# A change to a kernel

A Trainium2 kernel in Tile for eight cores. Each change is traced through the code before it is run; then its result is given, and at the end why.

## The inputs

From the reference program:

~~~python
kernel_name = 'mk_prb_d1_jaxref_r8_49486a'
~~~

The reference program's inputs, by name, type and shape, before any split over the cores:

~~~text
L0_attn_hidden_states: bfloat16 [2, 1024, 512]
L0_attn_up_w: bfloat16 [128, 512]
L0_attn_gate_w: bfloat16 [128, 512]
L0_attn_local_point: bfloat16 [128]
L0_attn_local_approx_output: bfloat16 [512, 128]
L0_attn_fuse_weight: bfloat16 [512, 128, 6]
L0_attn_discount_factor: bfloat16 [6]
L0_attn_ffn_gate_w: bfloat16 [1248, 512]
L0_attn_ffn_up_w: bfloat16 [1248, 512]
L0_attn_ffn_down_w: bfloat16 [512, 1248]
L0_ffn_w_gate: bfloat16 [1376, 512]
L0_ffn_w_up: bfloat16 [1376, 512]
L0_ffn_w_down: bfloat16 [512, 1376]
L0_ffn_s_gate: bfloat16 [1]
L0_ffn_s_up: bfloat16 [1]
L0_ffn_s_down: bfloat16 [1]
~~~

## The kernel

This version passes the check below.

~~~python
import math
from contextlib import ExitStack
import concourse.bass as bass
import concourse.masks as masks
from concourse import mybir
from concourse.libnrt import PhysicalAddress, get_dma_mask_from_physical, logical_to_physical_core_id
AX = ("core_a", "core_b", "hbm")
BF = mybir.dt.bfloat16
F32 = mybir.dt.float32
I16 = mybir.dt.int16
A = mybir.AluOpType
ACTF = mybir.ActivationFunctionType
XAX = mybir.AxisListType.X
ET = mybir.EngineType
H = 512
KT = 4
F1 = 1248
F2 = 1376
CH = 344
S7 = math.sqrt(7.0)
EPS = 1e-5
GROUP = [list(range(8))]
def input_shard_spec():
    return {"L0_attn_hidden_states": (None, AX, None)}
def kernel(tc, ins, outs):
    nc = tc.nc
    out = outs[0]
    x_d = ins["L0_attn_hidden_states"]
    V, S, G, P = nc.vector, nc.scalar, nc.gpsimd, nc.tensor
    def after(later, earlier):
        tc.add_manual_dep(
            later.ins, earlier.ins.name,
            mybir.DependencyInfo(mybir.DependencyClass.Sync, mybir.DependencyReason.DATA),
            reason="order",
        )
    with ExitStack() as es:
        wp = es.enter_context(tc.sbuf_pool(name="wp", bufs=1))
        sp = es.enter_context(tc.sbuf_pool(name="sp", bufs=1))
        rot = es.enter_context(tc.sbuf_pool(name="rot", bufs=3))
        tip = es.enter_context(tc.sbuf_pool(name="tip", bufs=2))
        work = es.enter_context(tc.psum_pool(name="work", bufs=4))
        accp = es.enter_context(tc.psum_pool(name="accp", bufs=2))
        d2p = es.enter_context(tc.psum_pool(name="d2p", bufs=2))
        es.enter_context(tc.manual_schedule(engines={ET.PE, ET.Activation, ET.DVE, ET.SP, ET.Pool}))
        def wt(shape, dt, name):
            return wp.tile(shape, dt, name=name)
        def st(shape, name, dt=F32):
            return sp.tile(shape, dt, name=name)
        SH = F2 * H // 8
        SHF = SH // 128
        xb = wt([128, 2, H], BF, "xb")
        shard = wt([128, 3, SHF], BF, "shard")
        gnat = wt([128, H], BF, "gnat")
        unat = wt([128, H], BF, "unat")
        lnat = wt([128, 4, 128], BF, "lnat")
        fnat = wt([128, 4, 768], BF, "fnat")
        nc.sync.dma_start(out=xb[:], in_=x_d.rearrange("t p h -> p t h"))
        def load_shard(eng, pid, i, k):
            eng.dma_start(
                out=shard[:, i, :],
                in_=ins[k][:, :].flatten()[bass.ds(pid * SH, SH)].rearrange("(p f) -> p f", p=128),
            )
        pid_a = S.partition_id()
        pid_s = nc.sync.partition_id()
        load_shard(nc.scalar, pid_a, 0, "L0_ffn_w_gate")
        load_shard(nc.scalar, pid_a, 1, "L0_ffn_w_up")
        load_shard(nc.sync, pid_s, 2, "L0_ffn_w_down")
        nc.sync.dma_start(out=gnat[:], in_=ins["L0_attn_gate_w"][:, :])
        nc.sync.dma_start(out=unat[:], in_=ins["L0_attn_up_w"][:, :])
        nc.sync.dma_start(
            out=lnat[:], in_=ins["L0_attn_local_approx_output"].rearrange("(p a) s -> p a s", a=4)
        )
        f_src = ins["L0_attn_fuse_weight"].rearrange("(p a) s g -> p a (s g)", a=4)
        nc.sync.dma_start(out=fnat[:, 0:2, :], in_=f_src[:, 0:2, :])
        sc3 = st([128, 3], "sc3", BF)
        for i, k in enumerate(("L0_ffn_s_gate", "L0_ffn_s_up", "L0_ffn_s_down")):
            nc.sync.dma_start(out=sc3[:, i : i + 1], in_=ins[k][:].partition_broadcast(128))
        wz = wt([128, 512], BF, "wz")
        V.memset(wz[:].bitcast(F32), 0.0)
        ones = st([128, 128], "ones")
        V.memset(ones[:], 1.0)
        tb = st([128, 2], "tb")
        S.activation(tb[:, 0:1], ones[:, 0:1], ACTF.Silu)
        ident = st([128, 128], "ident", BF)
        masks.make_identity(nc, ident[:])
        mhalf = st([128, 2], "mhalf")
        G.memset(mhalf[:], -0.5)
        ecst = st([128, 6], "ecst")
        G.memset(ecst[:], math.e)
        lp = st([128, 1], "lp", BF)
        disc = st([128, 6], "disc", BF)
        G.dma_start(out=disc[:], in_=ins["L0_attn_discount_factor"][:].partition_broadcast(128))
        G.dma_start(out=lp[:], in_=ins["L0_attn_local_point"].rearrange("(p o) -> p o", o=1))
        warm = work.tile([128, 512], F32, name="warm", tag="w")
        for i in range(11):
            P.matmul(warm[:], lhsT=wz[:, 0:128], rhs=wz[:], start=True, stop=True)
        allp = st([128, 8, 4], "allp")
        with tc.collective(replica_groups=GROUP, shared_outs=[allp[:]], sems=1) as cc:
            stt = st([128, 2, 6], "stt")
            mv = st([128, 2, 2], "mv")
            ve = st([128, 2], "ve")
            nm = st([128, 2], "nm")
            rstd = st([128, 2], "rstd")
            rm = st([128, 6], "rm")
            cm = st([128, 6], "cm")
            lpf = st([128, 1], "lpf")
            for t in range(2):
                V.bn_stats(out=stt[:, t, :], in_=xb[:, t, :])
            for t in range(2):
                V.bn_aggr(out=mv[:, t, :], in_=stt[:, t, :])
            V.tensor_scalar(rm[:, 0:1], disc[:, 0:1], -1.0, None, A.mult)
            V.tensor_scalar(ve[:], mv[:, :, 1], EPS, None, A.add)
            V.tensor_tensor(rm[:, 1:6], disc[:, 0:5], disc[:, 1:6], A.subtract)
            V.tensor_scalar(nm[:], mv[:, :, 0], -1.0, None, A.mult)
            V.tensor_copy(lpf[:], lp[:])
            G.tensor_tensor(rstd[:], ve[:], mhalf[:], A.pow)
            junk = wt([128, H], BF, "junk")
            junk2 = wt([128, SHF], BF, "junk2")
            part = st([128, 4], "part")
            sa = st([128, 2], "sa")
            S.activation(junk2[:], shard[:, 0, :], ACTF.Abs, accum_out=part[:, 0:1])
            V.tensor_reduce(part[:, 1:2], shard[:, 1, :], XAX, A.add, apply_absolute_value=True)
            S.activation(junk2[:, 0:500], shard[:, 2, 0:500], ACTF.Abs, accum_out=part[:, 2:3])
            psum = V.tensor_reduce(part[:, 3:4], shard[:, 2, 500:SHF], XAX, A.add, apply_absolute_value=True)
            after(nc.sync.dma_start(out=fnat[:, 2:4, :], in_=f_src[:, 2:4, :]), psum)
            cc.remote_dma_broadcast_einops(allp[:], part[:], remote_sem=cc.sems[0], repeat="R p f -> S p R f")
            cc.wait_inc(cc.sems[0], 16, acquire=[allp[:]])
        G.tensor_tensor(cm[:], ecst[:], rm[:], A.pow)
        def ptile():
            return work.tile([128, KT, 128], BF, name="pt", tag="w")
        xn = wt([128, 2, H], BF, "xn")
        xnT = wt([128, KT, 256], BF, "xnT")
        for t in range(2):
            V.tensor_scalar(xn[:, t, :], xb[:, t, :], mv[:, t, 0:1], rstd[:, t : t + 1], A.subtract, A.mult)
        gtT = wt([128, KT, 128], BF, "gtT")
        upT = wt([128, KT, 128], BF, "upT")
        fT = wt([128, 6, H], BF, "fT")
        laoT = wt([128, H], BF, "laoT")
        fv = fnat[:].rearrange("p a (s g) -> p a g s", g=6)
        def fuse_tr(g):
            pt = ptile()
            for a in range(4):
                P.transpose(pt[:, a, :], lnat[:, a, :] if g < 0 else fv[:, a, g, :], ident[:])
            dst = laoT[:] if g < 0 else fT[:, g, :]
            S.copy(dst.rearrange("s (p a) -> s a p", a=4), pt[:])
        for src, dst in ((gnat, gtT), (unat, upT)):
            pt = ptile()
            for k in range(KT):
                P.transpose(pt[:, k, :], src[:, 128 * k : 128 * k + 128], ident[:])
            S.copy(dst[:], pt[:])
        for t in range(2):
            S.activation(junk[:], xb[:, t, :], ACTF.Abs, bias=nm[:, t : t + 1], accum_out=sa[:, t : t + 1])
        for t in range(2):
            pt = ptile()
            for k in range(KT):
                P.transpose(pt[:, k, :], xn[:, t, 128 * k : 128 * k + 128], ident[:])
            V.tensor_copy(xnT[:, :, 128 * t : 128 * t + 128], pt[:])
        fuse_tr(-1)
        ga = work.tile([128, 512], F32, name="ga", tag="w")
        for k in range(KT):
            P.matmul(ga[:, 0:256], lhsT=gtT[:, k, :], rhs=xnT[:, k, :], start=k == 0, stop=k == KT - 1)
        for k in range(KT):
            P.matmul(ga[:, 256:512], lhsT=upT[:, k, :], rhs=xnT[:, k, :], start=k == 0, stop=k == KT - 1)
        psw = work.tile([128, 32], F32, name="psw", tag="w")
        P.matmul(psw[:], lhsT=ones[:], rhs=allp[:].rearrange("p r c -> p (r c)"), start=True, stop=True)
        beta = st([128, 2], "beta")
        qsx = st([128, 2], "qsx")
        V.scalar_tensor_tensor(beta[:], sa[:], 1.0 / H, rstd[:], A.mult, A.mult)
        V.tensor_scalar(qsx[:], beta[:], EPS, None, A.add)
        tot = st([128, 4], "tot")
        V.tensor_reduce(tot[:], psw[:].rearrange("p (r c) -> p c r", c=4), XAX, A.add)
        V.reciprocal(qsx[:], qsx[:])
        f1g = wt([128, KT, F1], BF, "f1g")
        f1u = wt([128, KT, F1], BF, "f1u")
        f1d = wt([128, 10, H], BF, "f1d")
        f2g = wt([128, KT, F2], BF, "f2g")
        f2u = wt([128, KT, F2], BF, "f2u")
        f2d = wt([128, 11, H], BF, "f2d")
        qb = wt([128, 2, 1408], BF, "qb")
        qT = wt([128, 2, 11, 128], BF, "qT")
        T = nc.sync.dma_start_transpose
        for w, k in ((f2g, "L0_ffn_w_gate"), (f2u, "L0_ffn_w_up")):
            for a, b in ((0, 688), (688, 1376)):
                T(out=w[:, :, a:b], in_=ins[k][a:b, :])
        for a, b in ((0, 640), (640, 1248)):
            for w, k in ((f1g, "L0_attn_ffn_gate_w"), (f1u, "L0_attn_ffn_up_w")):
                T(out=w[:, :, a:b], in_=ins[k][a:b, :])
        for a, b in ((0, 5), (5, 10)):
            T(out=f2d[:, a:b, :], in_=ins["L0_ffn_w_down"][:, 128 * a : 128 * b])
        T(out=f2d[:, 10:11, :], in_=ins["L0_ffn_w_down"][:, F2 - 128 : F2])
        dl = wt([128, 256], F32, "dl")
        dk = wt([128, 256], F32, "dk")
        dk1 = wt([128, 256], F32, "dk1")
        tm = wt([128, 7, 256], BF, "tm")
        xqi = wt([128, 2, H], I16, "xqi")
        xq = wt([128, 2, H], BF, "xq")
        xqT = wt([128, KT, 256], BF, "xqT")
        wm = st([128, 3], "wm")
        rs = st([128, 3], "rs")
        gcuc = st([128, 2, 2], "gcuc")
        gc, uc = gcuc[:, 0, :], gcuc[:, 1, :]
        auc = st([128, 2], "auc")
        def xqa(t):
            V.tensor_scalar(xqi[:, t, :], xb[:, t, :], mv[:, t, 0:1], qsx[:, t : t + 1], A.subtract, A.mult)
        def xqb(t):
            V.tensor_scalar(xq[:, t, :], xqi[:, t, :], -8.0, 7.0, A.max, A.min)
        def power(m):
            V.scalar_tensor_tensor(
                tm[:, m + 1, :], tm[:, m, :], cm[:, m : m + 1], (dk if m == 4 else dl)[:], A.mult, A.mult
            )
        S.copy(tm[:, 0, :], ga[:, 256:512])
        V.scalar_tensor_tensor(qsx[:], qsx[:], S7, rstd[:], A.mult, A.mult)
        V.tensor_tensor(tot[:, 2:3], tot[:, 2:3], tot[:, 3:4], A.add)
        V.tensor_scalar(dl[:], ga[:, 0:256], lpf[:], None, A.subtract)
        V.tensor_scalar(wm[:], tot[:, 0:3], 1.0 / (F2 * H), None, A.mult)
        G.tensor_scalar(dk1[:], dl[:], -2.5, None, A.is_ge)
        G.tensor_tensor(dk[:], dk1[:], dl[:], A.mult)
        G.tensor_scalar(dk1[:], dl[:], 2.5, None, A.is_le)
        G.tensor_tensor(dk[:], dk1[:], dk[:], A.mult)
        xqa(0)
        V.tensor_scalar(rs[:], wm[:], EPS, None, A.add)
        power(0)
        V.reciprocal(rs[:], rs[:])
        xqa(1)
        power(1)
        V.tensor_tensor(wm[:], wm[:], sc3[:], A.mult)
        xqb(0)
        power(2)
        xqb(1)
        power(3)
        V.tensor_scalar(gc, beta[:], wm[:, 0:1], None, A.mult)
        V.tensor_scalar(uc, beta[:], wm[:, 1:2], None, A.mult)
        power(4)
        V.scalar_tensor_tensor(auc[:], uc, -1.0, uc, A.mult, A.max)
        power(5)
        for m in range(3):
            fuse_tr(m)
        for t in range(2):
            pt = ptile()
            for k in range(KT):
                P.transpose(pt[:, k, :], xq[:, t, 128 * k : 128 * k + 128], ident[:])
            S.copy(xqT[:, :, 128 * t : 128 * t + 128], pt[:])
        for m in range(3, 6):
            fuse_tr(m)
        acc = [accp.tile([128, H], F32, name="acc%d" % t, tag="acc") for t in range(2)]
        d2 = [d2p.tile([128, H], F32, name="d2_%d" % t, tag="d2") for t in range(2)]
        def attn(t, g0=0, g1=7, lo=0, hi=512):
            for g in range(g0, g1):
                w = laoT[:, lo:hi] if g == 0 else fT[:, g - 1, lo:hi]
                P.matmul(acc[t][:, lo:hi], lhsT=tm[:, g, 128 * t : 128 * t + 128], rhs=w, start=g == 0, stop=g == 6)
        def ternA(w, i, act=False):
            n = w.shape[1] * w.shape[2]
            tmp = tip.tile([128, 2560], I16, name="ti")
            tv = tmp[:, 0:n].rearrange("p (a b) -> p a b", a=w.shape[1])
            if act:
                S.activation(tv, w, ACTF.Copy, scale=rs[:, i : i + 1])
            else:
                V.tensor_scalar(tv, w, rs[:, i : i + 1], None, A.mult)
            return tv
        def ternB(w, tv):
            V.tensor_scalar(w, tv, -1.0, 1.0, A.max, A.min)
        def tern2(w, i, c, act=(False, False)):
            ws = [w[:, :, CH * j : CH * j + CH] for j in (c, c + 1)]
            tv = [ternA(x, i, y) for x, y in zip(ws, act)]
            for x, y in zip(ws, tv):
                ternB(x, y)
        s2 = wt([128, 2, F2], F32, "s2")
        def f2mm(w, c, t):
            ps = work.tile([128, 512], F32, name="ps2", tag="w")
            for k in range(KT):
                P.matmul(
                    ps[:, 0:CH], lhsT=xqT[:, k, 128 * t : 128 * t + 128], rhs=w[:, k, CH * c : CH * c + CH],
                    start=k == 0, stop=k == KT - 1,
                )
            return ps
        for g in range(5):
            attn(0, g, g + 1)
            attn(1, g, g + 1)
        rr = {}
        def gate_relu(c):
            for t in range(2):
                ps = f2mm(f2g, c, t)
                rr[c, t] = rot.tile([128, CH], F32, name="r2", bufs=6)
                S.activation(rr[c, t][:], ps[:, 0:CH], ACTF.Relu, scale=gc[:, t : t + 1])
        def gate_sq(c, pool=False):
            for t in range(2):
                dst, r = s2[:, t, CH * c : CH * c + CH], rr[c, t]
                if pool:
                    G.tensor_tensor(dst, r[:], r[:], A.mult)
                else:
                    S.activation(dst, r[:], ACTF.Square)
        tern2(f2g, 0, 0, act=(True, False))
        gate_relu(0)
        for t in range(2):
            attn(t, 5, 7)
        tern2(f2g, 0, 2, act=(True, False))
        gate_relu(1)
        gate_sq(0)
        gate_sq(1, pool=True)
        gate_relu(2)
        gate_sq(2)
        gate_relu(3)
        gate_sq(3, pool=True)
        G.memset(qb[:, :, 1280:1312], 0.0)
        oscl = st([128, 2], "oscl")
        mx = st([128, 2, 4], "mx")
        gam = st([128, 2], "gam")
        qs = st([128, 2], "qs")
        for c in range(4):
            cs = slice(CH * c, CH * c + CH)
            if c in (0, 2):
                tern2(f2u, 1, c, act=(True, False))
            for t in range(2):
                ps = f2mm(f2u, c, t)
                V.tensor_tensor(s2[:, t, cs], ps[:, 0:CH], s2[:, t, cs], A.mult)
            for t in range(2):
                V.tensor_reduce(mx[:, t, c : c + 1], s2[:, t, cs], XAX, A.max, apply_absolute_value=True)
        V.tensor_reduce(gam[:], mx[:], XAX, A.max)
        V.tensor_tensor(gam[:], gam[:], auc[:], A.mult)
        V.tensor_scalar(qs[:], gam[:], EPS, None, A.add)
        V.reciprocal(qs[:], qs[:])
        V.scalar_tensor_tensor(qs[:], qs[:], 127.0, uc, A.mult, A.mult)
        V.tensor_scalar(oscl[:], gam[:], wm[:, 2:3], 1.0 / 127.0, A.mult, A.mult)
        qi = [rot.tile([128, F2], I16, name="qi") for t in range(2)]
        def quantA(t):
            V.tensor_scalar(qi[t][:], s2[:, t, :], qs[:, t : t + 1], None, A.mult)
        def quantB(t):
            V.tensor_scalar(qb[:, t, 0:1280], qi[t][:, 0:1280], -128.0, 127.0, A.max, A.min)
            V.tensor_scalar(qb[:, t, 1312:1408], qi[t][:, 1280:1376], -128.0, 127.0, A.max, A.min)
        accs = [wt([128, H], F32, "accs%d" % t) for t in range(2)]
        h1 = wt([128, 10, 256], BF, "h1")
        pend = {}
        for j in range(10):
            a = 128 * j if j < 9 else F1 - 128
            ps = work.tile([128, 512], F32, name="ps1", tag="w")
            for k in range(KT):
                P.matmul(ps[:, 0:256], lhsT=f1g[:, k, a : a + 128], rhs=xnT[:, k, :], start=k == 0, stop=k == KT - 1)
            for k in range(KT):
                P.matmul(ps[:, 256:512], lhsT=f1u[:, k, a : a + 128], rhs=xnT[:, k, :], start=k == 0, stop=k == KT - 1)
            sg = rot.tile([128, 256], F32, name="sg")
            S.activation(sg[:], ps[:, 0:256], ACTF.Silu)
            V.tensor_tensor(h1[:, j, :], ps[:, 256:512], sg[:], A.mult)
            if j < 4:
                (quantA, quantB)[j // 2](j % 2)
            elif j < 6:
                V.tensor_tensor(accs[j - 4][:], acc[j - 4][:], xb[:, j - 4, :], A.add)
            if j == 4:
                for t in range(2):
                    T(out=qT[:, t, :, :], in_=qb[:, t, :])
                for a, b in ((0, 5), (5, 9)):
                    T(out=f1d[:, a:b, :], in_=ins["L0_attn_ffn_down_w"][:, 128 * a : 128 * b])
                T(out=f1d[:, 9:10, :], in_=ins["L0_attn_ffn_down_w"][:, F1 - 128 : F1])
            if j == 9:
                V.memset(h1[0:32, 9, :], 0.0)
            if j == 4:
                pend[0] = ternA(f2d[:, 0:5, :], 2, act=True)
            if j == 6:
                ternB(f2d[:, 0:5, :], pend[0])
            if j == 8:
                pend[1] = ternA(f2d[:, 5:10, :], 2)
                pend[2] = ternA(f2d[:, 10:11, :], 2)
        ternB(f2d[:, 5:10, :], pend[1])
        ternB(f2d[:, 10:11, :], pend[2])
        pieces = [(0, 0, 256), (0, 256, 512), (1, 0, 256), (1, 256, 512)]
        ev = []
        for i, (t, lo, hi) in enumerate(pieces):
            e = wt([128, 8, hi - lo], BF, "ev%d" % i)
            G.memset(e[:, 1:8, :].bitcast(F32), 0.0)
            ev.append(e)
        def f1down(t, j0, j1, lo=0, hi=512):
            for j in range(j0, j1):
                P.matmul(
                    acc[t][:, lo:hi], lhsT=h1[:, j, 128 * t : 128 * t + 128], rhs=f1d[:, j, lo:hi],
                    start=j == 0, stop=j == 9,
                )
        def ffn2down(t, j0, j1):
            for j in range(j0, j1):
                P.matmul(d2[t][:], lhsT=qT[:, t, j, :], rhs=f2d[:, j, :], start=j == 0, stop=j == 10)
        with tc.collective(replica_groups=GROUP, shared_outs=[e[:, 1:8, :] for e in ev], sems=len(pieces)) as cc:
            def send(i):
                e, sem = ev[i], cc.sems[i]
                for arm in tc.SwitchCoreId([ET.Pool], n=128):
                    lg = int(arm.logical)
                    r = lg % 8
                    mine = arm.pa.phys
                    def phys(rank):
                        return logical_to_physical_core_id(lg - r + rank, arm.node_id_4, trn_type="TRN2")
                    if r != 0:
                        pa = PhysicalAddress.from_phys(phys(0), node_id=arm.node_id_4)
                        cc.remote_dma(
                            e[:, r, :], e[:, 0, :], remote_sem=sem, pid=pa.pnc, routing_id=pa.rid,
                            dma_engine_mask=get_dma_mask_from_physical(mine, phys(0)),
                        )
                    else:
                        if i == 0:
                            cc.wait_entry_barrier(synchronizes=[x[:, 1:8, :] for x in ev])
                        n = sum(bin(get_dma_mask_from_physical(phys(k), mine)).count("1") for k in range(1, 8))
                        cc.wait_inc(sem, n, acquire=[e[:, 1:8, :]])
                t, lo, hi = pieces[i]
                nc.sync.dma_start(out=out[t, :, lo:hi].rearrange("(r p) f -> p r f", p=128), in_=e[:])
            def combine(t):
                V.scalar_tensor_tensor(accs[t][:], d2[t][:], oscl[:, t : t + 1], accs[t][:], A.mult, A.add)
            def finish(i):
                t, lo, hi = pieces[i]
                f1down(t, 0, 10, lo, hi)
                V.tensor_tensor(ev[i][:, 0, :], acc[t][:, lo:hi], accs[t][:, lo:hi], A.add)
                send(i)
            ffn2down(0, 0, 11)
            combine(0)
            ffn2down(1, 0, 5)
            finish(0)
            finish(1)
            ffn2down(1, 5, 11)
            combine(1)
            finish(2)
            finish(3)
~~~

## The check

Each version is built for the chip and then run in the instruction-level simulator with its race detector on. The run must end, and the outputs must be finite and agree with the reference within bounds. A version can fail by a data race, a semaphore race, a deadlock, NaN or inf, wrong values, a read of memory that it has not written, or a refusal by the build. The simulator fills memory that was never written with NaN and refuses most reads of bytes that still belong to an earlier tile. Tile gives a tile its slot at its first write; tiles of one tag take their slots in the order in which the code first writes them, while other ready work may be reordered; a deadlock over slots is found when the kernel is built.

## Change 1, to the kernel above

~~~diff
--- before.py
+++ after.py
@@ -72,9 +72,6 @@
         )
         f_src = ins["L0_attn_fuse_weight"].rearrange("(p a) s g -> p a (s g)", a=4)
         nc.sync.dma_start(out=fnat[:, 0:2, :], in_=f_src[:, 0:2, :])
-        sc3 = st([128, 3], "sc3", BF)
-        for i, k in enumerate(("L0_ffn_s_gate", "L0_ffn_s_up", "L0_ffn_s_down")):
-            nc.sync.dma_start(out=sc3[:, i : i + 1], in_=ins[k][:].partition_broadcast(128))
         wz = wt([128, 512], BF, "wz")
         V.memset(wz[:].bitcast(F32), 0.0)
         ones = st([128, 128], "ones")
@@ -94,7 +91,7 @@
         warm = work.tile([128, 512], F32, name="warm", tag="w")
         for i in range(11):
             P.matmul(warm[:], lhsT=wz[:, 0:128], rhs=wz[:], start=True, stop=True)
-        allp = st([128, 8, 4], "allp")
+        allp = st([128, 8, 5], "allp")
         with tc.collective(replica_groups=GROUP, shared_outs=[allp[:]], sems=1) as cc:
             stt = st([128, 2, 6], "stt")
             mv = st([128, 2, 2], "mv")
@@ -116,13 +113,17 @@
             G.tensor_tensor(rstd[:], ve[:], mhalf[:], A.pow)
             junk = wt([128, H], BF, "junk")
             junk2 = wt([128, SHF], BF, "junk2")
-            part = st([128, 4], "part")
+            part = st([128, 5], "part")
             sa = st([128, 2], "sa")
             S.activation(junk2[:], shard[:, 0, :], ACTF.Abs, accum_out=part[:, 0:1])
-            V.tensor_reduce(part[:, 1:2], shard[:, 1, :], XAX, A.add, apply_absolute_value=True)
             S.activation(junk2[:, 0:500], shard[:, 2, 0:500], ACTF.Abs, accum_out=part[:, 2:3])
-            psum = V.tensor_reduce(part[:, 3:4], shard[:, 2, 500:SHF], XAX, A.add, apply_absolute_value=True)
+            S.activation(junk2[:, 0:300], shard[:, 1, 0:300], ACTF.Abs, accum_out=part[:, 1:2])
+            V.tensor_reduce(part[:, 3:4], shard[:, 2, 500:SHF], XAX, A.add, apply_absolute_value=True)
+            psum = V.tensor_reduce(part[:, 4:5], shard[:, 1, 300:SHF], XAX, A.add, apply_absolute_value=True)
             after(nc.sync.dma_start(out=fnat[:, 2:4, :], in_=f_src[:, 2:4, :]), psum)
+            sc3 = st([128, 3], "sc3", BF)
+            for i, k in enumerate(("L0_ffn_s_gate", "L0_ffn_s_up", "L0_ffn_s_down")):
+                nc.sync.dma_start(out=sc3[:, i : i + 1], in_=ins[k][:].partition_broadcast(128))
             cc.remote_dma_broadcast_einops(allp[:], part[:], remote_sem=cc.sems[0], repeat="R p f -> S p R f")
             cc.wait_inc(cc.sems[0], 16, acquire=[allp[:]])
         G.tensor_tensor(cm[:], ecst[:], rm[:], A.pow)
@@ -161,15 +162,13 @@
             P.matmul(ga[:, 0:256], lhsT=gtT[:, k, :], rhs=xnT[:, k, :], start=k == 0, stop=k == KT - 1)
         for k in range(KT):
             P.matmul(ga[:, 256:512], lhsT=upT[:, k, :], rhs=xnT[:, k, :], start=k == 0, stop=k == KT - 1)
-        psw = work.tile([128, 32], F32, name="psw", tag="w")
+        psw = work.tile([128, 40], F32, name="psw", tag="w")
         P.matmul(psw[:], lhsT=ones[:], rhs=allp[:].rearrange("p r c -> p (r c)"), start=True, stop=True)
         beta = st([128, 2], "beta")
         qsx = st([128, 2], "qsx")
+        tot = st([128, 5], "tot")
         V.scalar_tensor_tensor(beta[:], sa[:], 1.0 / H, rstd[:], A.mult, A.mult)
         V.tensor_scalar(qsx[:], beta[:], EPS, None, A.add)
-        tot = st([128, 4], "tot")
-        V.tensor_reduce(tot[:], psw[:].rearrange("p (r c) -> p c r", c=4), XAX, A.add)
-        V.reciprocal(qsx[:], qsx[:])
         f1g = wt([128, KT, F1], BF, "f1g")
         f1u = wt([128, KT, F1], BF, "f1u")
         f1d = wt([128, 10, H], BF, "f1d")
@@ -179,8 +178,8 @@
         qb = wt([128, 2, 1408], BF, "qb")
         qT = wt([128, 2, 11, 128], BF, "qT")
         T = nc.sync.dma_start_transpose
-        for w, k in ((f2g, "L0_ffn_w_gate"), (f2u, "L0_ffn_w_up")):
-            for a, b in ((0, 688), (688, 1376)):
+        for a, b in ((0, 688), (688, 1376)):
+            for w, k in ((f2g, "L0_ffn_w_gate"), (f2u, "L0_ffn_w_up")):
                 T(out=w[:, :, a:b], in_=ins[k][a:b, :])
         for a, b in ((0, 640), (640, 1248)):
             for w, k in ((f1g, "L0_attn_ffn_gate_w"), (f1u, "L0_attn_ffn_up_w")):
@@ -209,30 +208,32 @@
                 tm[:, m + 1, :], tm[:, m, :], cm[:, m : m + 1], (dk if m == 4 else dl)[:], A.mult, A.mult
             )
         S.copy(tm[:, 0, :], ga[:, 256:512])
-        V.scalar_tensor_tensor(qsx[:], qsx[:], S7, rstd[:], A.mult, A.mult)
-        V.tensor_tensor(tot[:, 2:3], tot[:, 2:3], tot[:, 3:4], A.add)
         V.tensor_scalar(dl[:], ga[:, 0:256], lpf[:], None, A.subtract)
-        V.tensor_scalar(wm[:], tot[:, 0:3], 1.0 / (F2 * H), None, A.mult)
+        V.reciprocal(qsx[:], qsx[:])
         G.tensor_scalar(dk1[:], dl[:], -2.5, None, A.is_ge)
         G.tensor_tensor(dk[:], dk1[:], dl[:], A.mult)
         G.tensor_scalar(dk1[:], dl[:], 2.5, None, A.is_le)
         G.tensor_tensor(dk[:], dk1[:], dk[:], A.mult)
+        power(0)
+        V.scalar_tensor_tensor(qsx[:], qsx[:], S7, rstd[:], A.mult, A.mult)
+        V.tensor_reduce(tot[:], psw[:].rearrange("p (r c) -> p c r", c=5), XAX, A.add)
+        power(1)
         xqa(0)
+        power(2)
+        xqa(1)
+        V.tensor_tensor(tot[:, 1:3], tot[:, 1:3], tot[:, 4:2:-1], A.add)
+        xqb(0)
+        V.tensor_scalar(wm[:], tot[:, 0:3], 1.0 / (F2 * H), None, A.mult)
+        xqb(1)
         V.tensor_scalar(rs[:], wm[:], EPS, None, A.add)
-        power(0)
+        power(3)
         V.reciprocal(rs[:], rs[:])
-        xqa(1)
-        power(1)
-        V.tensor_tensor(wm[:], wm[:], sc3[:], A.mult)
-        xqb(0)
-        power(2)
-        xqb(1)
-        power(3)
-        V.tensor_scalar(gc, beta[:], wm[:, 0:1], None, A.mult)
-        V.tensor_scalar(uc, beta[:], wm[:, 1:2], None, A.mult)
         power(4)
-        V.scalar_tensor_tensor(auc[:], uc, -1.0, uc, A.mult, A.max)
-        power(5)
+        G.tensor_tensor(wm[:], wm[:], sc3[:], A.mult)
+        G.tensor_scalar(gc, beta[:], wm[:, 0:1], None, A.mult)
+        G.tensor_scalar(uc, beta[:], wm[:, 1:2], None, A.mult)
+        G.tensor_scalar(auc[:], uc, -1.0, None, A.mult)
+        G.tensor_tensor(auc[:], auc[:], uc, A.max)
         for m in range(3):
             fuse_tr(m)
         for t in range(2):
@@ -289,32 +290,39 @@
                     G.tensor_tensor(dst, r[:], r[:], A.mult)
                 else:
                     S.activation(dst, r[:], ACTF.Square)
-        tern2(f2g, 0, 0, act=(True, False))
-        gate_relu(0)
-        for t in range(2):
-            attn(t, 5, 7)
-        tern2(f2g, 0, 2, act=(True, False))
-        gate_relu(1)
-        gate_sq(0)
-        gate_sq(1, pool=True)
-        gate_relu(2)
-        gate_sq(2)
-        gate_relu(3)
-        gate_sq(3, pool=True)
         G.memset(qb[:, :, 1280:1312], 0.0)
         oscl = st([128, 2], "oscl")
         mx = st([128, 2, 4], "mx")
         gam = st([128, 2], "gam")
         qs = st([128, 2], "qs")
-        for c in range(4):
+        def up(c):
             cs = slice(CH * c, CH * c + CH)
-            if c in (0, 2):
-                tern2(f2u, 1, c, act=(True, False))
             for t in range(2):
                 ps = f2mm(f2u, c, t)
                 V.tensor_tensor(s2[:, t, cs], ps[:, 0:CH], s2[:, t, cs], A.mult)
             for t in range(2):
                 V.tensor_reduce(mx[:, t, c : c + 1], s2[:, t, cs], XAX, A.max, apply_absolute_value=True)
+        tern2(f2g, 0, 0)
+        power(5)
+        for t in range(2):
+            attn(t, 5, 6)
+        gate_relu(0)
+        for t in range(2):
+            attn(t, 6, 7)
+        gate_sq(0, pool=True)
+        tern2(f2u, 1, 0)
+        gate_relu(1)
+        gate_sq(1)
+        tern2(f2g, 0, 2)
+        up(0)
+        up(1)
+        tern2(f2u, 1, 2, act=(True, True))
+        gate_relu(2)
+        gate_relu(3)
+        gate_sq(2)
+        gate_sq(3, pool=True)
+        up(2)
+        up(3)
         V.tensor_reduce(gam[:], mx[:], XAX, A.max)
         V.tensor_tensor(gam[:], gam[:], auc[:], A.mult)
         V.tensor_scalar(qs[:], gam[:], EPS, None, A.add)
~~~

### Trace

1. The hunks in order.
 (a) The `sc3` tile and its three SP DMAs leave the preamble.
 (b) `allp` goes from [128,8,4] to [128,8,5].
 (c) `part` goes to [128,5]. The shard 1 sum splits into S columns 0:300 (slot 1) and V columns 300:688 (slot 4). `sc3` and its DMAs now follow the `fnat` DMA.
 (d) `psw` goes to 40 columns and `tot` to 5. The `tot` reduce and the `qsx` reciprocal move down.
 (e) The f2 weight transposes interleave gate and up.
 (f) The V scalar chain is reordered. `wm*sc3`, `gc`, `uc`, `auc` move to G, and `tot[:, 4:2:-1]` appears.
 (g) The FFN2 gate/up block is reordered, with `up(c)` as a function. `power(5)` and `attn` g=5,6 move, and so do the engines of some ternary passes.

2. Partial sums. SHF = 1376*512/8/128 = 688.
 Slot 0 is shard 0 whole, slot 1 is shard 1 0:300, slot 2 is shard 2 0:500, slot 3 is shard 2 500:688, slot 4 is shard 1 300:688. Every column is counted once and all five slots are written before the broadcast.
 `junk2` is rewritten by three S activations and never read. Its 300- and 500-wide outputs fit 688.

3. Does the broadcast still match? `allp[:]` is 8 ranks of 5 floats and `part[:]` is 5 floats, so `"R p f -> S p R f"` binds f=5 on both sides. Each rank's run is 20 bytes at 20r, a multiple of the fp32 size.
 The wait is 16 for 8 senders. Partitions and ranks are unchanged and only the run length grows, so nothing printed alters the increments. The lowering of the broadcast is not printed.
 Flattened, `allp` has 40 columns, equal to `psw`. That is 160 bytes of a 2 KiB bank. `c=5` splits it into 8 ranks.

4. Does `tot[:, 4:2:-1]` pair the right slots? It yields indices 4, 3. Added to 1:3, this gives tot1+tot4 (shard 1) and tot2+tot3 (shard 2), which is correct.
 Output and in0 are the same bytes, and in1 (columns 3,4) is disjoint from the output. The Trainium skill on VectorE admits step -1 in the data path. Whether the slicing helper accepts a negative step is not printed; this stays a small open risk.
 `wm` is then taken from `tot[:, 0:3]` after the add.

5. The `qsx` chain on V: +EPS, then reciprocal, then the S7*rstd multiply, then `xqa(0)`. Each comes before its reader. `sa` and `rstd` exist earlier.
 `power(0)` needs `tm[0]` (S copy of `ga`), `cm` and `dl`, all written before it.
 `power(4)` reads `dk`, which the G instructions above have written.

6. `wm` moved to G. `rs` must use the mean without `sc3`: `V.tensor_scalar(rs[:], wm[:], EPS...)` is written before `G.tensor_tensor(wm[:], wm[:], sc3[:], A.mult)`. Tile tracks the read-before-write across V and G.
 The later `oscl` uses the scaled `wm[:, 2:3]`, as before.
 Operands: fp32 times bf16, then pointer scalars `wm[:, 0:1]` and `wm[:, 1:2]`, then `max`. All are in SBUF, so the rule that GpSimd cannot touch PSUM is kept. `auc = max(-uc, uc)` is the same value.
 The page on Pool says consecutive instructions do not order different cores. Here every element stays on its own partition, and Tile adds semaphores.

7. `sc3` in its new place. SP runs `fnat` 2:4 (after `psum`), then the three `sc3` loads, then the transposes.
 `psum` waits only for the shards and earlier V work, which needs nothing from later SP DMAs. The load precedes its only reader, the G multiply, and Tile waits on the DMA. All three columns are written.

8. `work` slots (4). In order: warm 1, gnat 2, unat 3, xn 4 and 5, lao 6, ga 7, psw 8, fuse 0-2 9-11, xq 12 and 13, fuse 3-5 14-16.
 Could the delayed `tot` reduce lock PE? Tile 12 may need psw released. V reaches the reduce after `dl`, reciprocal, `power(0)` and the `qsx` multiply, needing only `ga`, `tm[0]` and `cm`. None depends on tile 9 or later.
 Tiles 12 and 13 then need `xq`, which V writes after the reduce and without PE. Closed.

9. FFN2 order, by engine.
 PE: attn g0-4, attn g5, gate0 (17,18), attn g6, gate1 (19,20), up0 (21,22), up1 (23,24), gate2 (25,26), gate3 (27,28), up2, up3.
 V: tern f2g 0/1, power(5), tern f2u 0/1, tern f2g 2/3, up0, up1, ternB f2u 2/3, up2, up3.
 S: relu0, relu1, sq1, ternA f2u 2, ternA f2u 3, relu2, relu3, sq2. G: sq0, sq3.
 Tile 21 needs 17, released by relu0. Tile 25 needs 21, released by V in up0. up0 needs sq0 (G), which needs relu0. up1 needs sq1, which stands on S before the ternA pair.
 Tile 29 needs 25, released by relu2. relu2 needs V's earlier f2g 2/3 pass, G's `gc` and PE. No cycle.

10. `tip` has two slots. Every `tern2` takes two tiles through ternA, ternA, ternB, ternB. The S pair for f2u 2/3 waits for V's ternB of f2g 2/3, which comes before up0; V's own ternB then waits for S. One direction at a time.
 `r2` has six slots. c3 t0 and t1 reuse the slots of c0 t0 and t1, read by G's sq0. G reaches sq0 after the `wm` work and the `qb` memset, needing nothing from relu3. Closed.

11. Data of the reordered block. `gate_relu(1)` uses f2g columns 344:688, done by the first tern2. up(0) and up(1) use f2u 0:688, done. gate2 and gate3 use 688:1376 after the third tern2, up2 and up3 after the fourth.
 `s2` for each chunk is squared before its up multiply: sq0, sq1 before up0, up1, and sq2, sq3 before up2, up3. All eight `mx` elements are written before `gam`.
 The transposes write 0:688 and 688:1376 of both weights from one SP stream, so no second transposing stream arises.

12. attn: g=5 reads `tm[5]` from `power(4)` and g=6 reads `tm[6]` from `power(5)`, written above it. Starts at g=0 and stops at g=6 remain, each `acc` in its own bank, so the gate matmuls between them do not clear its bits.

13. Weighing. No unordered access, starved slot or wrong sum was found. The riskiest access is `tot[:, 4:2:-1]`, closed arithmetically by `part` slots 3 and 4, with only the helper's acceptance unseen. Next is the in-place G update of `wm`, closed by `rs` being written before it. The forecast is a pass.

Verdict before the run: it passes the check (chance of passing: 86 in 100).

### Result

The version was refused by the build.

~~~text
AssertionError: tensor_tensor on nc.gpsimd: max with in0 dt.float32, in1 dt.float32 and out dt.float32 has no Pool-engine datapath: with a floating-point out the Pool engine runs only pow, or add, subtract and mult on floating-point inputs (neuron-cc: NCC_IBIR766 "the Pool engine only supports pow/add/subtract/mult for float TensorTensor", or NCC_IXCG966 / NCC_IXCG083 when in0 is a 32- or 64-bit integer); use nc.vector.tensor_tensor
~~~

## Trying a fix

The message refuses a `tensor_tensor` on `nc.gpsimd` with `max` and fp32 for in0, in1 and out: with a float output, Pool runs only `pow`, or add, subtract and mult on float inputs. The only such line is `G.tensor_tensor(auc[:], auc[:], uc, A.max)`, which change 1 brought in when it moved `auc` off V. Step 6 lists this `max` and checks only its memory and value. The other G `tensor_tensor` calls use `pow` or `mult` on float inputs, including the new `wm` times `sc3`, so none repeats the slip. A repair can take the maximum on V, whose `tensor_tensor` has it. The sole reader of `auc` is the `gam` multiply; placed just before it, the V line leaves the negation, `gc` and `uc` on G, and V does not wait for G's scalar chain ahead of the ternary passes.

~~~diff
--- before.py
+++ after.py
@@ -234,5 +234,4 @@
         G.tensor_scalar(uc, beta[:], wm[:, 1:2], None, A.mult)
         G.tensor_scalar(auc[:], uc, -1.0, None, A.mult)
-        G.tensor_tensor(auc[:], auc[:], uc, A.max)
         for m in range(3):
             fuse_tr(m)
@@ -325,4 +324,5 @@
         up(3)
         V.tensor_reduce(gam[:], mx[:], XAX, A.max)
+        V.tensor_tensor(auc[:], auc[:], uc, A.max)
         V.tensor_tensor(gam[:], gam[:], auc[:], A.mult)
         V.tensor_scalar(qs[:], gam[:], EPS, None, A.add)
~~~

V then computes max(-uc, uc) in fp32 before `gam` reads it, and Tile makes V wait for G's write of `auc` and `uc`. G reaches those from the early `wm`, before its squares, so no cycle appears, and no tile is added. A refusal hidden behind the first one remains possible: the negative step in `tot[:, 4:2:-1]` was already built, being earlier in the code, but the later reordered block was not. A pass is likely. Chance of passing: 88 in 100.

The patched version passed the check.

The pass confirms that moving the maximum to V removes the refusal, and that the reordered block builds and gives right values; the patched version was not run on a chip. The patch cures the fault for the check. It gives up only the maximum on G. It adds no wait of V on G beyond the one that change 1 already needed: there the `gam` multiply waited for G's `auc`, and now the maximum just before it does. The try's word "only" is too narrow: step 6 also looked at the ordering and the partitions of the moved operations. The old `V.scalar_tensor_tensor` before the `gam` multiply would also drop G's negation. "Already built" is too strong: a refusal at the `max` line showed only that the `tot[:, 4:2:-1]` call was accepted, not the whole build.

## Why change 1 failed

The message itself gives the deciding rule: Pool has its own list of operations for a `tensor_tensor` with a floating-point output, and an operation outside it is refused at the call. Before the change these lines were protected because the absolute value was one `V.scalar_tensor_tensor(auc[:], uc, -1.0, uc, A.mult, A.max)` on VectorE. The G `tensor_scalar` calls, `A.is_ge` and `A.is_le` among them, are another instruction, of which the message does not speak.

On a chip. The build refuses this version, so no program exists and nothing reaches a chip.

The trace in hindsight. Step 6 went wrong. It names the maximum among the moved operations and tests ordering, memory space, partition locality and arithmetic. It assumed that an ALU operation VectorE accepts is also accepted by Pool in `tensor_tensor`. The printed G `tensor_tensor` calls of the passing kernel used `mult` and `pow`, so `max` was the one new operation there and needed its own check.

Step 13 then ranked `tot[:, 4:2:-1]` as the riskiest access. The patched version leaves that line alone and passes, so the negative step builds and pairs the right slots. Step 6 also leaned on Tile for the G ordering, which agrees with the patched version keeping the `wm`, `gc` and `uc` lines on G.

To carry over. When a change moves floating-point work from VectorE to a `tensor_tensor` on GpSimd, check the ALU operation itself against what Pool runs (pow, add, subtract, mult), besides checking that the operands are in SBUF.
